# A change to a kernel

A Trainium2 kernel in raw Bass. Each change is traced through the code before it is run; then its result is given, and at the end why.

## The inputs

From the reference program:

~~~python
kernel_name = 'mk_pixart_seq_d1_seqx_r4_8f379d'
~~~

The reference program's inputs, by name, type and shape:

~~~text
x: float32 [8, 512, 256]
cond_1024: float32 [8, 256]
ctx_1024: float32 [8, 64, 256]
L0_xcond_ln_gamma: float32 [256]
L0_xcond_ln_beta: float32 [256]
L0_xcond_Wq: float32 [256, 256]
L0_xcond_Wk: float32 [256, 256]
L0_xcond_Wv: float32 [256, 256]
L0_xcond_router_W: float32 [768, 3]
L0_xcond_router_b: float32 [3]
L0_xcond_e_w1: float32 [3, 768, 512]
L0_xcond_e_b1: float32 [3, 512]
L0_xcond_e_w2: float32 [3, 512, 256]
L0_xcond_e_b2: float32 [3, 256]
L0_xcond_gate_w1: float32 [768, 256]
L0_xcond_gate_b1: float32 [256]
L0_xcond_gate_w2: float32 [256, 256]
L0_xcond_gate_b2: float32 [256]
L0_xcond_out_w: float32 [256, 256]
L0_xcond_out_b: float32 [256]
~~~

## The kernel

This version passes the check below. Parts that the changes do not touch are left out, as marked.

~~~python
from contextlib import ExitStack
import concourse.bass as bass
from concourse import mybir
F32 = mybir.dt.float32
F32R = mybir.dt.float32r
ALU = mybir.AluOpType
ACT = mybir.ActivationFunctionType
AX_X = mybir.AxisListType.X
PART = 128
LN_EPS = 1e-05
SPLIT_PASSES = ((0, 0), (0, 1), (1, 0))
HI, LO = 0, 1
def build(nc, x, cond, ctx, ln_gamma, ln_beta, Wq, Wk, Wv, router_W, router_b,
          e_w1, e_b1, e_w2, e_b2, gate_w1, gate_b1, gate_w2, gate_b2, out_w, out_b, out):
    B, T, H = x.shape
    NP = ctx.shape[1]
    E, _, R = e_w1.shape
    KC = H // PART
    NT = T // PART
    GB = H // PART
    EB = R // PART
    NB = GB + E * EB
    NCOL = NB * PART
    RP = 4
    NPAIR = B // 2
    assert 2 * NP == PART and B * NP == 512 and T == 512 and KC == 2
    FIRST = [0] + [GB + EB * e for e in range(E)]
    COUNT = [GB] + [EB] * E
    COLS = [slice(f * PART, (f + n) * PART) for f, n in zip(FIRST, COUNT)]
    NG = 1 + E
    GROUP_OF = [g for g in range(NG) for _ in range(COUNT[g])]
    STATS_SLOT = 8
    LAG = 2
    SLOTS = B * NB
    EARLY = 2
    es = ExitStack()
    with es:
        def sb(name, shape, dt=F32):
            return es.enter_context(nc.sbuf_tensor(name, shape, dt))
        def sem(name):
            return es.enter_context(nc.semaphore(name))
        XBUFS = 3
        xbuf = sb("xbuf", [PART, XBUFS, NT, H])
        w1n = sb("w1n", [PART, 2, KC, NCOL], F32R)
        VCOL = RP + NCOL
        VCOLS = [slice(RP + c.start if g else 0, RP + c.stop) for g, c in enumerate(COLS)]
        w1v = sb("w1v", [PART, KC, VCOL])
        STAGES = 3
# ... lines 49 to 54 left out
        SC = NP + RP
        qkr = sb("qkr", [PART, 2, KC, B, SC], F32R)
        vT = sb("vT", [PART, KC, B * NP])
        HRING = 3
# ... lines 59 to 74 left out
        NROWS = NB + 2 * KC + E * KC + B * KC
        rows = hf[0:NROWS, 0, 0:PART]
        gw2_raw = hf[:, 1, :].rearrange("p (k n) -> p k n", k=GB)
        cols = sb("cols", [PART, NROWS])
        C_B1, C_GAMMA, C_BETA = 0, NB, NB + KC
        C_B2 = C_BETA + KC
        C_COND = C_B2 + E * KC
        zb = sb("zb", [PART, NB, B])
        wr = sb("wr", [PART, 3 * KC, RP])
        rb_bc = sb("rb_bc", [8, E])
        lb = sb("lb", [8, RP])
        lb_diag = sb("lb_diag", [8, B, RP])
        lb_bc = sb("lb_bc", [PART, B, RP])
# ... lines 88 to 98 left out
        ph = sb("ph", [PART, 2, NT, RP])
        ctx_raw = work[:, 0:1024].rearrange("p (t h) -> p t h", t=4)
        pT = work[:, 1024:2048].rearrange("p (k n) -> p k n", k=KC)
        wkT = work[:, 2048:2560].rearrange("p (k n) -> p k n", k=KC)
        gT = work[:, 2560:3072].rearrange("p (k n) -> p k n", k=KC)
# ... lines 104 to 107 left out
        acc = work[:, 0:1024].rearrange("p (t h) -> p t h", t=NT)
        tg = work[:, 1024:2048].rearrange("p (t h) -> p t h", t=NT)
        bsum = work[:, 2048:3072].rearrange("p (t h) -> p t h", t=NT)
        btmp = work[:, 3072:3584].rearrange("p (i h) -> p i h", i=2)
        ow_raw = work[:, 3584:4096].rearrange("p (k n) -> p k n", k=KC)
        b2_bc = work[:, 4096:4096 + E * KC * PART].rearrange("p (c n) -> p c n", n=PART)
        ewT = work[:, 4096:5120].rearrange("p (k n) -> p k n", k=KC)
        bank = [es.enter_context(nc.psum_tensor(f"bank{i}", [PART, 512], F32)) for i in range(8)]
        PAIR_BANK = (7, 6, 7, 6)
        FIRST_PAIR_BANK = (3, 4)
        ZBIAS_BANK = (2, 5, 6, 7)
        ZB, AB, MB = (0, 1, 2), (3, 4, 5), (6, 7)
# ... lines 120 to 126 left out
        s_pool0 = sem("s_pool0")
        s_prep = sem("s_prep")
        s_pv = sem("s_pv")
# ... lines 130 to 139 left out
        s_xT, s_nf, s_nhi, s_nlo = sem("s_xT"), sem("s_nf"), sem("s_nhi"), sem("s_nlo")
# ... lines 141 to 148 left out
        s_acc = sem("s_acc")
        s_comb = sem("s_comb")
        s_tg = sem("s_tg")
        s_bs = sem("s_bs")
        s_y = sem("s_y")
        s_o = sem("s_o")
# ... lines 155 to 159 left out
        def stage_of(kind, g):
            u = staged.index((kind, g))
            return u % STAGES, (s_stage[u % STAGES], 16 * (u // STAGES + 1))
        FIRST_PLAN = {1: ["own_lg", "zb1", "b2o"], 2: ["ewT0", "split2"], 3: ["fold0"], 4: ["vwp2", "zb2"], 5: ["ewT1"],
                      6: ["xT", "split3"], 7: ["fold1"], 8: ["vwp3", "zb3"], 9: ["sc"], 10: ["ewT2"],
                      11: ["fold2"], 12: ["wt"], 13: ["lg"]}
        EVEN_PLAN = {0: ["xT"], 4: ["sc"], 7: ["wt"], 9: ["lg"]}
        ODD_PLAN = {0: ["xT"], 1: ["vwp0"], 2: ["sc"], 4: ["vwp1"], 5: ["wt"], 7: ["lg"], 8: ["vwp2"], 10: ["vwp3"]}
        def plan(engine, b, j, when):
# ... lines 169 to 171 left out
            for now in at.get(j, ()) if nxt < B else ():
                name = now.rstrip("0123456789")
                n = int(now[len(name):] or 0)
                args, pre, post = {
                    "xT": ((nxt,), {"act": ["nx_hi"], "dve": ["nx_full", "nx_lo"]}, {}),
                    "sc": ((nxt,), {"act": ["exp"], "dve": ["score_max"]}, {"dve": ["weights"]}),
                    "wt": ((nxt,), {"act": ["wT_copy"]}, {}),
# ... lines 179 to 187 left out
                if engine == "pe":
                    steps += [(name, *args)] if when == "pre" and name != "split" else []
                else:
                    steps += [(f, *args) for f in (pre if when == "pre" else post).get(engine, [])]
            if when == "post" and engine == "act" and j == GB + LAG:
                steps.append(("gate_tanh", b))
            if when == "post" and engine == "dve":
                if b == 0 and j in (1, 2):
                    steps.append(("stats" if j == 1 else "normalise", 1))
                if b + 2 < B and j in (STATS_SLOT, STATS_SLOT + 2):
                    steps.append(("stats" if j == STATS_SLOT else "normalise", b + 2))
            return steps
        def run_plan(steps, engine, b, j, when):
            for name, *args in plan(engine, b, j, when):
                steps[name](*args)
        PREP = {n: i + 1 for i, n in enumerate(
            ("wkT", "wqT", "pT0", "pT1", "gT", "vT0", "qk0", "cols", "qk1", "lb", "vT1", "lb_bc"))}
        PV = {n: i + 1 for i, n in enumerate(
            ("wkT", "pT0", "gT", "cols", "qk0", "qk1", "lb", "wr_lo", "lb_bc", "b2_bc"))}
        PA = {n: i + 1 for i, n in enumerate(("wqT", "pT1", "vT0", "qk0", "qk1", "vT1"))}
        def score_parts(half):
            return bank[MB[half]][:, 0:4 * SC].rearrange("p (t a n) -> p t a n", t=2, a=2)
        small = {"gate_b1": (C_B1, gate_b1.rearrange("(r c) -> r c", c=PART)),
                 "e_b1": (C_B1 + GB, e_b1.rearrange("e (i c) -> (e i) c", c=PART)),
                 "gamma": (C_GAMMA, ln_gamma.rearrange("(r c) -> r c", c=PART)),
                 "beta": (C_BETA, ln_beta.rearrange("(r c) -> r c", c=PART)),
                 "e_b2": (C_B2, e_b2.rearrange("e (i c) -> (e i) c", c=PART)),
                 "cond": (C_COND, cond.rearrange("b (i c) -> (b i) c", c=PART))}
        def load_rows(eng, name):
            first, src = small[name]
            eng.dma_start(rows[first:first + src.shape[0], :], src).then_inc(s_rows, 16)
        @blk.sync
        def _(sp):
            def load_x(b):
                sp.dma_start(xbuf[:, b % XBUFS, :, :], x[b].rearrange("(t p) h -> p t h", p=PART))\
                  .then_inc(s_x[b % XBUFS], 16)
            def first_layer(g, part):
                w = gate_w1 if g == 0 else e_w1[g - 1]
                return w[part * H:(part + 1) * H, :].rearrange("(k p) n -> p k n", p=PART)
            def load_w1v(g):
                sp.dma_start(w1v[:, :, RP + COLS[g].start:RP + COLS[g].stop], first_layer(g, 1)).then_inc(s_w1v[g], 16)
            def load_staged(kind, g):
                u = staged.index((kind, g))
# ... lines 231 to 238 left out
                if kind == "w2":
                    dst = stage[:, u % STAGES, :, :].rearrange("p k n -> p (k n)").rearrange(
                        "p (i h) -> p i h", h=H)
                    src = e_w2[g].rearrange("(i p) h -> p i h", p=PART)
                else:
                    dst = stage[:, u % STAGES, :, 0:COUNT[g] * PART]
                    src = first_layer(g, 0 if kind == "n" else 2)
                sp.dma_start(dst, src).then_inc(s_stage[u % STAGES], 16)
            def square(w):
                return w.rearrange("(k p) n -> p k n", p=PART)
            def load_vw(b, g):
                sp.wait_ge(s_plo, NG * (b // 2) + g + 1)
                sp.wait_ge(s_phi, NG * (b // 2) + g + 1)
                if b >= 1:
                    sp.wait_ge(s_z, NB * (b - 1) + FIRST[g] + COUNT[g])
                r = NP * (b % 2)
                for half in range(2):
                    sp.dma_start(vw[NP * half:NP * (half + 1), :, VCOLS[g]].bitcast(F32),
                                 vw_pair[r:r + NP, :, VCOLS[g]].bitcast(F32)).then_inc(s_dup[g], 16)
            sp.dma_start(wk_raw, square(Wk)).then_inc(s_wk, 16)
            sp.dma_start(wq_raw, square(Wq)).then_inc(s_wq, 16)
# ... lines 260 to 267 left out
            load_staged("n", 1)
            sp.wait_ge(s_prep, PREP["wqT"])
            sp.dma_start(ow_raw, square(out_w)).then_inc(s_ow, 16)
            load_x(1)
# ... lines 272 to 286 left out
            def store(b):
                for half in range(2):
                    sp.wait_ge(s_o, 2 * b + half + 1)
                    tiles = slice(2 * half, 2 * half + 2)
                    sp.dma_start(out[b].rearrange("(t p) h -> p t h", p=PART)[:, tiles, :],
                                 xbuf[:, b % XBUFS, tiles, :]).then_inc(s_out, 16)
            for b in range(B):
                for g in range(NG):
# ... lines 295 to 304 left out
        def _(pe):
            readers = {}
            def take(i, last_reader=None):
                if i in readers:
                    pe.wait_ge(*readers[i])
                readers[i] = last_reader
                return bank[i]
            def split_product(dst, pairs, first=True, last=True):
                n = len(pairs) * len(SPLIT_PASSES)
                i = 0
                for lhs, rhs in pairs:
                    for a, c in SPLIT_PASSES:
                        mm = pe.matmul(dst, lhs(a), rhs(c), start=first and i == 0, stop=last and i == n - 1)
                        i += 1
                return mm
            def x_transpose(b):
                pe.wait_ge(s_xhat, b + 1)
                for k in range(KC):
                    dst = take(MB[k], (s_nf, KC * b + k + 1))
                    for t in range(NT):
                        mm = pe.transpose(dst[:, t * PART:(t + 1) * PART], xhat[:, t, k * PART:(k + 1) * PART],
                                          ident[:, :])
                mm.then_inc(s_xT, 1)
            def nx_lhs(b, k, t):
                return lambda part: nx[:, b % 2, part, k, t * PART:(t + 1) * PART]
            def scores(b):
                pe.wait_ge(s_nlo, KC * (b + 1))
                pe.wait_ge(s_nhi, KC * (b + 1))
                for t in range(NT):
                    if t % 2 == 0:
                        dst = take(MB[t // 2], (s_s, 2 * b + t // 2 + 1))
                    o = dst[:, (t % 2) * 2 * SC:(t % 2 + 1) * 2 * SC]
                    for k in range(KC):
                        pe.matmul(o, nx_lhs(b, k, t)(HI), qkr[:, :, k, b, :], start=k == 0, stop=False,
                                  skip_group_check=True)
                        mm = pe.matmul(o[:, 0:SC], nx_lhs(b, k, t)(LO), qkr[:, HI, k, b, :], start=False,
                                       stop=k == KC - 1, skip_group_check=True)
                mm.then_inc(s_sc, 1)
            def w_transpose(b):
                pe.wait_ge(s_wc, b + 1)
                if b == 0:
                    pe.wait_ge(s_pool0, 4)
                dst = take(MB[1], (s_wT, b + 1))
                for t in range(NT):
                    mm = pe.transpose(dst[:, t * PART:(t + 1) * PART].bitcast(F32R),
                                      wcat[:, t, :, :].rearrange("p a n -> p (a n)"), ident_r[:, :])
                mm.then_inc(s_wt, 1)
            def logits(b):
                pe.wait_ge(s_wT, b + 1)
                pe.wait_ge(s_dup[0], 32 * (b + 1))
                dst = take(MB[1], (s_lgin, b + 1))
                for t in range(NT):
                    mm = pe.matmul(dst[:, 2 * t * RP:2 * (t + 1) * RP], wT[:, b % 2, t * PART:(t + 1) * PART],
                                   vw[:, :, 0:RP], start=True, stop=True)
                mm.then_inc(s_lg, 1)
            def pair_product(pair, g, dst=None):
                pe.wait_ge(s_w1v[g], 16)
                done = (s_plo, NG * pair + g + 1)
                dst = take(dst if dst is not None else PAIR_BANK[g], done)
                if g == 0 and pair == 0:
                    pe.wait_ge(s_pool0, 5)
                n = VCOLS[g].stop - VCOLS[g].start
                for k in range(KC):
                    mm = pe.matmul(dst[:, 0:n], vT[:, k, pair * PART:(pair + 1) * PART], w1v[:, k, VCOLS[g]],
                                   start=k == 0, stop=k == KC - 1)
                mm.then_inc(s_vwp, 1)
            def w2_transpose(e):
                i, arrived = stage_of("w2", e)
                pe.wait_ge(*arrived)
                raw = stage[:, i, :, :].rearrange("p k n -> p (k n)").rearrange("p (i h) -> p i h", h=H)
                for k in range(KC):
                    dst = take(MB[k], (s_ewc, KC * e + k + 1))
                    for i in range(EB):
                        mm = pe.transpose(dst[:, i * PART:(i + 1) * PART], raw[:, i, k * PART:(k + 1) * PART],
                                          ident[:, :])
                mm.then_inc(s_ewT, 1)
            def w2_fold(e):
                pe.wait_ge(s_ewc, KC * (e + 1))
                pe.wait_ge(s_ow, 16)
                for i in range(EB):
                    if i % 2 == 0:
                        dst = take(MB[i // 2], (s_flo, 2 * e + i // 2 + 1))
                    for k in range(KC):
                        mm = pe.matmul(dst[:, (i % 2) * H:(i % 2 + 1) * H], ewT[:, k, i * PART:(i + 1) * PART],
                                       ow_raw[:, k, :], start=k == 0, stop=k == KC - 1)
                    if i % 2 == 1:
                        mm.then_inc(s_fold, 1)
            def anchor_product(g):
                i, arrived = stage_of("c", g)
                pe.wait_ge(*arrived)
                dst = take(ZBIAS_BANK[g], (s_zb, g + 1))
                for c in range(COUNT[g]):
                    for k in range(KC):
                        mm = pe.matmul(dst[:, c * B:(c + 1) * B], stage[:, i, k, c * PART:(c + 1) * PART],
                                       cols[:, C_COND + k:C_COND + B * KC:KC], start=k == 0, stop=k == KC - 1)
                mm.then_inc(s_zbc, 1)
            def b2_product():
                pe.wait_ge(s_ow, 16)
                pe.wait_ge(s_pv, PV["b2_bc"])
                for e in range(E):
                    if e % 2 == 0:
                        dst = take(MB[e // 2], (s_b2o, e // 2 + 1))
                    for k in range(KC):
                        mm = pe.matmul(dst[:, (e % 2) * H:(e % 2 + 1) * H], b2_bc[:, e * KC + k, :],
                                       ow_raw[:, k, :], start=k == 0, stop=k == KC - 1)
                mm.then_inc(s_b2p, 1)
            steps = {"xT": x_transpose, "sc": scores, "wt": w_transpose, "lg": logits, "vwp": pair_product,
                     "ewT": w2_transpose, "fold": w2_fold, "zb": anchor_product, "b2o": b2_product, "own_lg": logits}
            done = 0
            def prep(name, mm):
                nonlocal done
                done += 1
                assert PREP[name] == done
                mm.then_inc(s_prep, 1)
            def product(name, i, reader, lhs, rhs, n=B * NP, m=PART):
                dst = take(i, reader)
                for k in range(KC):
                    mm = pe.matmul(dst[0:m, 0:n], lhs(k), rhs(k), start=k == 0, stop=k == KC - 1)
                prep(name, mm)
            def turn(name, i, reader, raw):
                dst = take(i, reader)
                for j in range(KC):
                    for k in range(KC):
                        mm = pe.transpose(dst[:, j * H + k * PART:j * H + (k + 1) * PART],
                                          raw[:, k, j * PART:(j + 1) * PART], ident[:, :])
                prep(name, mm)
            pe.wait_ge(s_pool0, 2)
            pe.wait_ge(s_wk, 16)
            turn("wkT", 0, (s_pv, PV["wkT"]), wk_raw)
            pe.wait_ge(s_wq, 16)
            turn("wqT", 1, (s_pa, PA["wqT"]), wq_raw)
            pe.wait_ge(s_ctx, 16)
            for k in range(KC):
                dst = take(2 + k, (s_pv, PV["pT0"]) if k == 0 else (s_pa, PA["pT1"]))
                for t in range(4):
                    mm = pe.transpose(dst[:, t * PART:(t + 1) * PART], ctx_raw[:, t, k * PART:(k + 1) * PART],
                                      ident[:, :])
                prep(f"pT{k}", mm)
            pe.wait_ge(s_pv, PV["wkT"])
            pe.wait_ge(s_pa, PA["wqT"])
            dst = take(4, (s_pv, PV["gT"]))
            for j in range(KC):
                for k in range(KC):
                    mm = pe.matmul(dst[:, j * H:(j + 1) * H], wkT[:, k, j * PART:(j + 1) * PART], wqT[:, k, :],
                                   start=k == 0, stop=k == KC - 1)
            prep("gT", mm)
            def values(j):
                product(f"vT{j}", 2 + j, (s_pa, PA[f"vT{j}"]), lambda k: wv_raw[:, k, j * PART:(j + 1) * PART],
                        lambda k: pT[:, k, :])
            pe.wait_ge(s_wv, 16)
            pe.wait_ge(s_pv, PV["pT0"])
            pe.wait_ge(s_pa, PA["pT1"])
            values(0)
            pe.wait_ge(s_pv, PV["gT"])
            for i in range(KC):
                product(f"qk{i}", i, (s_pv, PV[f"qk{i}"]),
                        lambda j: gT[:, j, i * PART:(i + 1) * PART], lambda j: pT[:, j, :])
                if i == 0:
                    pe.wait_ge(s_rows, 96)
                    prep("cols", pe.transpose(take(5, (s_pv, PV["cols"]))[:, 0:NROWS], rows,
                                              ident[0:NROWS, 0:NROWS]))
            x_transpose(0)
            pe.wait_ge(s_wr, 32)
            pe.wait_ge(s_pv, PV["cols"])
            product("lb", 5, (s_pv, PV["lb"]), lambda k: cols[:, C_COND + k:C_COND + B * KC:KC],
                    lambda k: wr[:, 2 * KC + k, :], n=RP, m=B)
            values(1)
            pe.wait_ge(s_pv, PV["lb"])
            prep("lb_bc", pe.matmul(take(5, (s_pv, PV["lb_bc"]))[:, 0:B * RP], ones8[:, :],
                                    lb_diag[:, :, :].rearrange("p b c -> p (b c)"), start=True, stop=True))
            pe.wait_ge(s_pv, PV["wr_lo"])
            scores(0)
            pe.wait_ge(s_pa, PA["vT1"])
            pair_product(0, 0, dst=FIRST_PAIR_BANK[0])
            pair_product(0, 1, dst=FIRST_PAIR_BANK[1])
            anchor_product(0)
            def first_layer_nx(s):
                b, j = divmod(s, NB)
                g = GROUP_OF[j]
                if b == 0 and j == FIRST[g]:
                    pe.wait_ge(s_w1hi, g + 1)
                    pe.wait_ge(s_w1lo, g + 1)
                if j == 0:
                    pe.wait_ge(s_nlo, KC * (b + 1))
                    pe.wait_ge(s_nhi, KC * (b + 1))
                dst = (bank[ZB[s % 3]] if s >= 3 else take(ZB[s % 3]))[:, :]
                block = slice(j * PART, (j + 1) * PART)
                split_product(dst, [(lambda part, k=k: w1n[:, part, k, block],
                                     lambda part, k=k: nx[:, b % 2, part, k, :]) for k in range(KC)], last=False)
            def first_layer_evidence(s):
                b, j = divmod(s, NB)
                g = GROUP_OF[j]
                if j == 0:
                    pe.wait_ge(s_wT, b + 1)
                if j == FIRST[g]:
                    pe.wait_ge(s_dup[g], 32 * (b + 1))
                for part in (HI, LO):
                    mm = pe.matmul(bank[ZB[s % 3]][:, :], vw[:, part, RP + j * PART:RP + (j + 1) * PART],
                                   wT[:, b % 2, :], start=False, stop=part == LO)
                mm.then_inc(s_z, 1)
            def second_layer(s):
# ... lines 506 to 508 left out
                pe.wait_ge(s_hlo, s + 1)
                if b == 0 and g == 0 and c == 0:
                    pe.wait_ge(s_gwhi, 1)
                    pe.wait_ge(s_gwlo, 1)
                if b == 0 and g > 0 and c % 2 == 0:
                    pe.wait_ge(s_flo, 2 * (g - 1) + c // 2 + 1)
                    pe.wait_ge(s_fhi, 2 * (g - 1) + c // 2 + 1)
                for half in range(2):
# ... lines 517 to 527 left out
                    if half == 0 and c == COUNT[g] - 1:
                        mm.then_inc(s_acc, 1)
                if c == COUNT[g] - 1:
                    mm.then_inc(s_acc, 1)
                else:
                    mm.then_inc(s_w2, 1)
# ... lines 534 to 548 left out
        def h_free(eng, s):
            b, j = divmod(s, NB)
            g = GROUP_OF[j]
            if j == FIRST[g] + COUNT[g] - 1:
                eng.wait_ge(s_acc, 2 * (NG * b + g + 1))
            else:
                eng.wait_ge(s_w2, s + 1 - (NG * b + g))
        @blk.scalar
        def _(act):
            for name in small:
                load_rows(act, name)
            def nx_hi(b):
                for k in range(KC):
                    act.wait_ge(s_nf, KC * b + k + 1)
                    if b >= 2 and k == 0:
                        act.wait_ge(s_z, NB * (b - 1))
                    act.copy(nx[:, b % 2, HI, k, :], nxf[:, k, :]).then_inc(s_nhi, 1)
            def exp(b):
                act.wait_ge(s_sc, b + 1)
                if b >= 1:
                    act.wait_ge(s_wc, b)
                for half in range(2):
                    act.copy(sm_e[:, 2 * half:2 * half + 2, :], score_parts(half)[:, :, 1, :]).then_inc(s_cross, 1)
                act.wait_ge(s_d, b + 1)
                act.activation(sm_e[:, :, 0:NP], sm_d[:, :, 0:NP], ACT.Exp, scale=H ** -0.5).then_inc(s_e, 1)
            def wT_copy(b):
                act.wait_ge(s_wt, b + 1)
                if b >= 2:
                    act.wait_ge(s_z, NB * (b - 1))
                act.copy(wT[:, b % 2, :], bank[MB[1]][:, :]).then_inc(s_wT, 1)
            def exp_router(b):
                act.wait_ge(s_d3, b + 1)
                act.activation(lge[:, :, 0:E], lgd[:, :, 0:E], ACT.Exp).then_inc(s_e3, 1)
            def pair_hi(pair, g, src=None):
                act.wait_ge(s_vwp, NG * pair + g + 1)
                if pair >= 1:
                    act.wait_ge(s_dup[g], 32 * 2 * pair)
                src = bank[src if src is not None else PAIR_BANK[g]]
                act.copy(vw_pair[:, HI, VCOLS[g]], src[:, 0:VCOLS[g].stop - VCOLS[g].start]).then_inc(s_phi, 1)
            def ew_copy(e):
                act.wait_ge(s_ewT, e + 1)
                if e >= 1:
                    act.wait_ge(s_fold, 2 * e)
                else:
                    act.wait_ge(s_b2p, 1)
                for k in range(KC):
                    act.copy(ewT[:, k, :], bank[MB[k]][:, :]).then_inc(s_ewc, 1)
            def fold_hi(e):
                for i in range(2):
                    act.wait_ge(s_fold, 2 * e + i + 1)
                    act.copy(w2[:, HI, e * EB + 2 * i:e * EB + 2 * i + 2, :].rearrange("p i h -> p (i h)"),
                             bank[MB[i]][:, :]).then_inc(s_fhi, 1)
            def gate_tanh(b):
                act.wait_ge(s_comb, 2 * (NG * b + 1))
                act.activation(tg, tg, ACT.Tanh, scale=0.5).then_inc(s_tg, 1)
            def w1_hi(g):
                i, arrived = stage_of("n", g)
                act.wait_ge(*arrived)
                act.copy(w1n[:, HI, :, COLS[g]], stage[:, i, :, 0:COUNT[g] * PART]).then_inc(s_w1hi, 1)
            steps = {"nx_hi": nx_hi, "exp": exp, "wT_copy": wT_copy, "exp_router": exp_router,
                     "pair_hi": pair_hi, "ew_copy": ew_copy, "fold_hi": fold_hi, "gate_tanh": gate_tanh,
                     "w1_hi": w1_hi}
            def prep(name, dst, i):
                act.wait_ge(s_prep, PREP[name])
                act.copy(dst, bank[i][:, :]).then_inc(s_pa, 1)
            prep("wqT", wqT.rearrange("p k n -> p (k n)"), 1)
            prep("pT1", pT[:, 1, :], 3)
            prep("vT0", vT[:, 0, :], 2)
            for i in range(KC):
                act.wait_ge(s_prep, PREP[f"qk{i}"])
                act.copy(qkr[:, HI, i, :, 0:NP], bank[i][:, :].rearrange("p (b n) -> p b n", b=B)).then_inc(s_pa, 1)
            nx_hi(0)
            prep("vT1", vT[:, 1, :], 3)
# ... lines 622 to 627 left out
            act.wait_ge(s_gw2, 16)
            act.copy(gw2[:, HI, :, :], gw2_raw).then_inc(s_gwhi, 1)
            for s in range(SLOTS):
                b, j = divmod(s, NB)
# ... lines 632 to 641 left out
                if s >= HRING:
                    h_free(act, s - HRING)
                act.activation(h[:, s % HRING, HI, :], z, ACT.Silu, bias=zb[:, j, b:b + 1]).then_inc(s_h, 1)
                run_plan(steps, "act", b, j, "post")
        @blk.vector
        def _(dve):
            chain = 0
            def link(ins):
                nonlocal chain
                chain += 1
                ins.then_inc(s_vc, 1)
                dve.wait_ge(s_vc, chain)
            def stats_of(b):
                dve.wait_ge(s_x[b % XBUFS], 16 * (b // XBUFS + 1))
                for t in range(NT):
                    ins = dve.bn_stats(stats[:, t, :], xbuf[:, b % XBUFS, t, :])
                link(ins)
                for t in range(NT):
                    ins = dve.bn_aggr(mv[:, t, :], stats[:, t, :])
                link(ins)
                if b >= 1:
                    dve.wait_ge(s_rstd, b)
                dve.tensor_scalar(ve[:, :], mv[:, :, 1], LN_EPS, None, ALU.add).then_inc(s_ve, 1)
            def normalise(b):
                dve.wait_ge(s_rstd, b + 1)
                if b >= 1:
                    dve.wait_ge(s_nhi, KC * b)
                    dve.wait_ge(s_nlo, KC * b)
                for t in range(NT):
                    ins = dve.tensor_scalar(xhat[:, t, :], xbuf[:, b % XBUFS, t, :], mv[:, t, 0:1],
                                            rstd[:, t:t + 1], ALU.subtract, ALU.mult)
                ins.then_inc(s_xhat, 1)
            def nx_full(b):
                dve.wait_ge(s_xT, b + 1)
                for k in range(KC):
                    dve.tensor_scalar(nxf[:, k, :], bank[MB[k]][:, :], cols[:, C_GAMMA + k:C_GAMMA + k + 1],
                                      cols[:, C_BETA + k:C_BETA + k + 1], ALU.mult, ALU.add).then_inc(s_nf, 1)
            def nx_lo(b):
                if b >= 2:
                    dve.wait_ge(s_z, NB * (b - 1))
                for k in range(KC):
                    dve.wait_ge(s_nhi, KC * b + k + 1)
                    dve.tensor_tensor(nx[:, b % 2, LO, k, :], nxf[:, k, :],
                                      nx[:, b % 2, HI, k, :].bitcast(F32), ALU.subtract).then_inc(s_nlo, 1)
            def over_last(v, n):
                return v.unsqueeze(2).broadcast_to([PART, NT, n])
            def score_max(b):
# ... lines 689 to 691 left out
                for half in range(2):
                    dve.wait_ge(s_cross, 2 * b + half + 1)
                    tiles = slice(2 * half, 2 * half + 2)
                    dve.tensor_tensor(sm_d[:, tiles, :], score_parts(half)[:, :, 0, :], sm_e[:, tiles, :],
                                      ALU.add).then_inc(s_s, 1)
                dve.wait_ge(s_s, 2 * b + 2)
                s = sm_d[:, :, 0:NP]
                dve.tensor_reduce(red[:, 0, :], s, AX_X, ALU.max).then_inc(s_max, 1)
                bias = lb_bc[:, b, :].unsqueeze(1).broadcast_to([PART, NT, RP])
                if b >= 1:
                    dve.wait_ge(s_lgin, b)
                dve.tensor_tensor(lgn[:, :, :], sm_d[:, :, NP:SC], bias, ALU.add).then_inc(s_lgn, 1)
                dve.wait_ge(s_max, b + 1)
                dve.tensor_tensor(s, s, over_last(red[:, 0, :], NP), ALU.subtract).then_inc(s_d, 1)
            def weights(b):
                dve.wait_ge(s_e, b + 1)
                link(dve.tensor_reduce(red[:, 1, :], sm_e[:, :, 0:NP], AX_X, ALU.add))
                link(dve.reciprocal(red[:, 2, :], red[:, 1, :]))
                link(dve.tensor_tensor(sm_d[:, :, 0:NP], sm_e[:, :, 0:NP], over_last(red[:, 2, :], NP), ALU.mult))
                if b >= 1:
                    dve.wait_ge(s_wt, b)
                link(dve.tensor_copy(wcat[:, :, HI, :], sm_d[:, :, 0:NP]))
                dve.tensor_tensor(wcat[:, :, LO, :], sm_d[:, :, 0:NP], wcat[:, :, HI, :].bitcast(F32),
                                  ALU.subtract).then_inc(s_wc, 1)
            def router_max(b):
                dve.wait_ge(s_lg, b + 1)
                dve.wait_ge(s_lgn, b + 1)
                src = bank[MB[1]][:, 0:NT * 2 * RP].rearrange("p (t a c) -> p t a c", t=NT, a=2)
                link(dve.tensor_tensor(lgn[:, :, :], src[:, :, LO, :], lgn[:, :, :], ALU.add))
                dve.tensor_tensor(lg[:, :, :], src[:, :, HI, :], lgn[:, :, :], ALU.add).then_inc(s_lgin, 1)
                dve.wait_ge(s_lgin, b + 1)
                link(dve.tensor_reduce(red3[:, 0, :], lg[:, :, 0:E], AX_X, ALU.max))
                if b >= 1:
                    dve.wait_ge(s_e3, b)
                dve.tensor_tensor(lgd[:, :, 0:E], lg[:, :, 0:E], over_last(red3[:, 0, :], E),
                                  ALU.subtract).then_inc(s_d3, 1)
            def router_prob(b):
                dve.wait_ge(s_e3, b + 1)
                link(dve.tensor_reduce(red3[:, 1, :], lge[:, :, 0:E], AX_X, ALU.add))
                link(dve.reciprocal(red3[:, 2, :], red3[:, 1, :]))
                link(dve.tensor_scalar(red3[:, 3, :], red3[:, 2, :], 0.5, None, ALU.mult))
                if b >= 2:
                    dve.wait_ge(s_bs, b - 1)
                dve.tensor_tensor(ph[:, b % 2, :, 0:E], lge[:, :, 0:E], over_last(red3[:, 3, :], E),
                                  ALU.mult).then_inc(s_ph, 1)
            def pair_lo(pair, g, src=None):
                dve.wait_ge(s_phi, NG * pair + g + 1)
                src = bank[src if src is not None else PAIR_BANK[g]]
                dve.tensor_tensor(vw_pair[:, LO, VCOLS[g]], src[:, 0:VCOLS[g].stop - VCOLS[g].start],
                                  vw_pair[:, HI, VCOLS[g]].bitcast(F32), ALU.subtract).then_inc(s_plo, 1)
            def fold_lo(e):
                for i in range(2):
                    dve.wait_ge(s_fhi, 2 * e + i + 1)
                    blocks = slice(e * EB + 2 * i, e * EB + 2 * i + 2)
                    dve.tensor_tensor(w2[:, LO, blocks, :].rearrange("p i h -> p (i h)"), bank[MB[i]][:, :],
                                      w2[:, HI, blocks, :].rearrange("p i h -> p (i h)").bitcast(F32),
                                      ALU.subtract).then_inc(s_flo, 1)
            def w1_lo(g):
                i, _ = stage_of("n", g)
                dve.wait_ge(s_w1hi, g + 1)
                dve.tensor_tensor(w1n[:, LO, :, COLS[g]], stage[:, i, :, 0:COUNT[g] * PART],
                                  w1n[:, HI, :, COLS[g]].bitcast(F32), ALU.subtract).then_inc(s_w1lo, 1)
            def z_bias(g):
                blocks = slice(FIRST[g], FIRST[g] + COUNT[g])
                dve.wait_ge(s_zbc, g + 1)
                dve.tensor_tensor(zb[:, blocks, :],
                                  bank[ZBIAS_BANK[g]][:, 0:COUNT[g] * B].rearrange("p (j b) -> p j b", b=B),
                                  cols[:, C_B1 + FIRST[g]:C_B1 + FIRST[g] + COUNT[g]].unsqueeze(2)
                                  .broadcast_to([PART, COUNT[g], B]), ALU.add).then_inc(s_zb, 1)
            def b2_out():
                dve.wait_ge(s_bc, 32)
                dve.wait_ge(s_b2p, 1)
                dve.tensor_tensor(b2o[:, 0:2, :], bank[MB[0]][:, :].rearrange("p (e h) -> p e h", e=2),
                                  outb_bc[:, :].unsqueeze(1).broadcast_to([PART, 2, H]), ALU.add).then_inc(s_b2o, 1)
                dve.tensor_tensor(b2o[:, 2, :], bank[MB[1]][:, 0:H], outb_bc[:, :], ALU.add).then_inc(s_b2o, 1)
            steps = {"stats": stats_of, "normalise": normalise, "nx_full": nx_full, "nx_lo": nx_lo,
                     "score_max": score_max, "weights": weights, "router_max": router_max,
                     "router_prob": router_prob, "pair_lo": pair_lo, "fold_lo": fold_lo, "w1_lo": w1_lo,
                     "z_bias": z_bias, "b2_out": b2_out}
            done = 0
            def prep(name, ins):
                nonlocal done
                done += 1
                assert PV[name] == done
                ins.then_inc(s_pv, 1)
            def prep_copy(name, dst, i, n=512):
                dve.wait_ge(s_prep, PREP[name])
                prep(name, dve.tensor_copy(dst, bank[i][:, 0:n]))
            dve.memset(ones8[:, :], 1.0)
            prep_copy("wkT", wkT.rearrange("p k n -> p (k n)"), 0)
            prep_copy("pT0", pT[:, 0, :], 2)
            prep_copy("gT", gT.rearrange("p k n -> p (k n)"), 4)
            stats_of(0)
            normalise(0)
            prep_copy("cols", cols[:, :], 5, NROWS)
            for i in range(KC):
                dve.wait_ge(s_pa, PA[f"qk{i}"])
                src = bank[i][:, :].rearrange("p (b n) -> p b n", b=B)
                prep(f"qk{i}", dve.tensor_tensor(qkr[:, LO, i, :, 0:NP], src, qkr[:, HI, i, :, 0:NP].bitcast(F32),
                                                 ALU.subtract))
            dve.wait_ge(s_wr, 32)
            dve.wait_ge(s_prep, PREP["lb"])
            link(dve.memset(lb[:, :], 0.0))
            link(dve.tensor_tensor(lb[:, 0:E], bank[5][0:8, 0:E], rb_bc[:, :], ALU.add))
            dve.wait_ge(s_pool0, 2)
            prep("lb", dve.tensor_tensor(lb_diag[:, :, :], ident[0:8, 0:B].unsqueeze(2).broadcast_to([8, B, RP]),
                                         lb[:, :].unsqueeze(1).broadcast_to([8, B, RP]), ALU.mult))
            nx_full(0)
            wr_nx = wr[:, 0:KC, :].unsqueeze(2).broadcast_to([PART, KC, B, RP])
            link(dve.tensor_copy(qkr[:, HI, :, :, NP:SC], wr_nx))
            prep("wr_lo", dve.tensor_tensor(qkr[:, LO, :, :, NP:SC], wr_nx, qkr[:, HI, :, :, NP:SC].bitcast(F32),
                                            ALU.subtract))
            nx_lo(0)
            prep_copy("lb_bc", lb_bc[:, :, :].rearrange("p b c -> p (b c)"), 5, B * RP)
            w1_lo(0)
            dve.wait_ge(s_pv, PV["lb_bc"])
            score_max(0)
            pair_lo(0, 0, src=FIRST_PAIR_BANK[0])
            weights(0)
            z_bias(0)
            pair_lo(0, 1, src=FIRST_PAIR_BANK[1])
            prep("b2_bc", dve.tensor_copy(b2_bc, cols[:, C_B2:C_B2 + E * KC].unsqueeze(2)
                                          .broadcast_to([PART, E * KC, PART])))
            w1_lo(1)
            dve.wait_ge(s_gwhi, 1)
            dve.tensor_tensor(gw2[:, LO, :, :], gw2_raw, gw2[:, HI, :, :].bitcast(F32), ALU.subtract)\
               .then_inc(s_gwlo, 1)
            def combine(b, g, half):
                u = 2 * (NG * b + g) + half
                tiles = slice(2 * half, 2 * half + 2)
                dve.wait_ge(s_acc, u + 1)
                src = bank[AB[u % 3]][:, :].rearrange("p (i h) -> p i h", i=2)
                if g == 0:
                    if b >= 1:
                        dve.wait_ge(s_y, 2 * b)
                    dve.tensor_tensor(tg[:, tiles, :], src, gb2_bc[:, :].unsqueeze(1)
                                      .broadcast_to([PART, 2, H]), ALU.add).then_inc(s_comb, 1)
                    return
                if g == 1 and half == 0:
                    dve.wait_ge(s_bs, b + 1)
                    if b >= 1:
                        dve.wait_ge(s_o, 2 * b)
                if g > 1:
                    dve.wait_ge(s_comb, u - 1)
                for i in range(2):
                    t = 2 * half + i
                    ins = dve.scalar_tensor_tensor(acc[:, t, :], src[:, i, :], ph[:, b % 2, t, g - 1:g],
                                                   (bsum if g == 1 else acc)[:, t, :], ALU.mult, ALU.add)
                ins.then_inc(s_comb, 1)
            def gated(b, half):
                tiles = slice(2 * half, 2 * half + 2)
                dve.wait_ge(s_tg, b + 1)
                dve.wait_ge(s_comb, 2 * NG * (b + 1) - 1 + half)
                dve.scalar_tensor_tensor(acc[:, tiles, :], tg[:, tiles, :], 1.0, acc[:, tiles, :],
                                         ALU.add, ALU.mult).then_inc(s_y, 1)
                if b == B - 1:
                    dve.wait_ge(s_y, 2 * b + half + 1)
                    xt = xbuf[:, b % XBUFS, tiles, :]
                    dve.tensor_tensor(xt, xt, acc[:, tiles, :], ALU.add).then_inc(s_o, 1)
            for s in range(SLOTS + LAG):
                b, j = divmod(s, NB)
                if s < SLOTS:
                    run_plan(steps, "dve", b, j, "pre")
                    dve.wait_ge(s_h, 2 * (s + 1))
                    if s >= HRING:
                        h_free(dve, s - HRING)
                    dve.tensor_tensor(h[:, s % HRING, LO, :], hf[:, s % 2, :],
                                      h[:, s % HRING, HI, :].bitcast(F32), ALU.subtract).then_inc(s_hlo, 1)
                if s >= LAG:
                    b2, j2 = divmod(s - LAG, NB)
                    g = GROUP_OF[j2]
                    if j2 == FIRST[g] + COUNT[g] - 1:
                        for half in range(2):
                            combine(b2, g, half)
                            if g == NG - 1:
                                gated(b2, half)
                if s < SLOTS:
                    run_plan(steps, "dve", b, j, "post")
        @blk.gpsimd
        def _(pool):
            chain = 0
            def link(ins):
                nonlocal chain
                chain += 1
                ins.then_inc(s_gc, 1)
                pool.wait_ge(s_gc, chain)
            def reciprocal_std(b):
                pool.wait_ge(s_ve, b + 1)
                if b >= 1:
                    pool.wait_ge(s_xhat, b)
                pool.tensor_tensor(rstd[:, :], ve[:, :], minus_half[:, :], ALU.pow).then_inc(s_rstd, 1)
            def bias_sum(b):
                pool.wait_ge(s_ph, b + 1)
                pool.wait_ge(s_b2o, 2)
                if b >= 1:
                    pool.wait_ge(s_comb, 2 * (NG * (b - 1) + 2))
                for t in range(NT):
                    p = ph[:, b % 2, t, :]
                    pool.tensor_scalar(bsum[:, t, :], b2o[:, 0, :], p[:, 0:1], 0.0, ALU.mult, ALU.add)
                    for e in (1, 2):
                        ins = pool.tensor_scalar(btmp[:, e - 1, :], b2o[:, e, :], p[:, e:e + 1], 0.0,
                                                 ALU.mult, ALU.add)
                    link(ins)
                    link(pool.tensor_tensor(bsum[:, t, :], bsum[:, t, :], btmp[:, 0, :], ALU.add))
                    ins = pool.tensor_tensor(bsum[:, t, :], bsum[:, t, :], btmp[:, 1, :], ALU.add)
                    if t < NT - 1:
                        link(ins)
                ins.then_inc(s_bs, 1)
            pool.memset(minus_half[:, :], -0.5)
            pool.memset(ident[:, :], 0.0).then_inc(s_pool0, 1)
            pool.wait_ge(s_pool0, 1)
            pool.affine_select(out=ident[:, :], in_=ident[:, :], compare_op=ALU.not_equal, fill=1.0, base=0,
                               pattern=[[-1, PART]], channel_multiplier=1).then_inc(s_pool0, 1)
            pool.memset(wr[:, :, :], 0.0).then_inc(s_pool0, 1)
            pool.wait_ge(s_pool0, 3)
            pool.dma_start(wr[:, :, 0:E], router_W.rearrange("(k p) e -> p k e", p=PART)).then_inc(s_wr, 16)
            pool.dma_start(rb_bc[:, :], router_b.partition_broadcast(8)).then_inc(s_wr, 16)
            pool.dma_start(gw2_raw, gate_w2.rearrange("(k p) n -> p k n", p=PART)).then_inc(s_gw2, 16)
            pool.dma_start(outb_bc[:, :], out_b.partition_broadcast(PART)).then_inc(s_bc, 16)
            pool.dma_start(gb2_bc[:, :], gate_b2.partition_broadcast(PART)).then_inc(s_bc, 16)
            pool.tensor_copy(ident_r[:, :], ident[:, :]).then_inc(s_pool0, 1)
            pool.wait_ge(s_wr, 32)
            pool.tensor_copy(w1v[:, :, 0:RP], wr[:, KC:2 * KC, :]).then_inc(s_pool0, 1)
            reciprocal_std(0)
            reciprocal_std(1)
            bias_sum(0)
            for b in range(B):
                for half in range(2 if b >= 1 else 0):
                    pool.wait_ge(s_y, 2 * (b - 1) + half + 1)
                    tiles = slice(2 * half, 2 * half + 2)
                    xt = xbuf[:, (b - 1) % XBUFS, tiles, :]
                    pool.tensor_tensor(xt, xt, acc[:, tiles, :], ALU.add).then_inc(s_o, 1)
                if b + 2 < B:
                    reciprocal_std(b + 2)
                if b + 1 < B:
                    bias_sum(b + 1)
_INS = ["x", "cond_1024", "ctx_1024", "L0_xcond_ln_gamma", "L0_xcond_ln_beta", "L0_xcond_Wq", "L0_xcond_Wk",
        "L0_xcond_Wv", "L0_xcond_router_W", "L0_xcond_router_b", "L0_xcond_e_w1", "L0_xcond_e_b1",
        "L0_xcond_e_w2", "L0_xcond_e_b2", "L0_xcond_gate_w1", "L0_xcond_gate_b1", "L0_xcond_gate_w2",
        "L0_xcond_gate_b2", "L0_xcond_out_w", "L0_xcond_out_b"]
def kernel(**inputs):
    import numpy as _np
    import concourse.bacc as _bacc
# ... lines 935 to 938 left out
    for name in _INS:
        a = _np.ascontiguousarray(inputs[name])
        arrays[f"in_{name}_dram"] = a
        args.append(nc.dram_tensor(f"in_{name}_dram", a.shape, _mybir.dt.from_np(a.dtype), kind="ExternalInput").ap())
    shape = tuple(inputs["x"].shape)
    args.append(nc.dram_tensor("out_0_dram", shape, _mybir.dt.float32, kind="ExternalOutput").ap())
# ... lines 945 to 948 left out
~~~

## The check

Each version is built for the chip and then run in the instruction-level simulator with its race detector on. The run must end, and the outputs must be finite and agree with the reference within bounds. A version can fail by a data race, a semaphore race, a deadlock, NaN or inf, wrong values, a read of memory that it has not written, or a refusal by the build. The simulator fills memory that was never written with NaN and refuses most reads of bytes that still belong to an earlier tile. The race detector takes semaphore waits and drains, with what follows from them, as order. Queue order serves between TensorE's matmuls and transposes, except in the row-tile case below; on another engine it does not order a compute instruction's write after an earlier compute instruction's read, whatever the distance. It also counts as data races, when nothing orders them, two engines on one PSUM bank and 32-partition quadrant, reads included; two matmuls from different row tiles of one tiling mode into one bank and quadrant; and two Pool instructions in which different Q7 cores both read or both write the same 16 partitions, the cores being counted from each operand's start partition. A wait on an engine's compute instruction covers its earlier compute instructions. Most reads of SBUF or PSUM bytes last written under another tensor's name are refused, padding included.

## Change 1, to the kernel above

~~~diff
--- before.py
+++ after.py
@@ -203,7 +203,7 @@
         PREP = {n: i + 1 for i, n in enumerate(
             ("wkT", "wqT", "pT0", "pT1", "gT", "vT0", "qk0", "cols", "qk1", "lb", "vT1", "lb_bc"))}
         PV = {n: i + 1 for i, n in enumerate(
-            ("wkT", "pT0", "gT", "cols", "qk0", "qk1", "lb", "wr_lo", "lb_bc", "b2_bc"))}
+            ("wkT", "pT0", "gT", "cols", "qk0", "qk1", "lb", "lb_bc"))}
         PA = {n: i + 1 for i, n in enumerate(("wqT", "pT1", "vT0", "qk0", "qk1", "vT1"))}
         def score_parts(half):
             return bank[MB[half]][:, 0:4 * SC].rearrange("p (t a n) -> p t a n", t=2, a=2)
@@ -400,7 +400,7 @@
                 mm.then_inc(s_zbc, 1)
             def b2_product():
                 pe.wait_ge(s_ow, 16)
-                pe.wait_ge(s_pv, PV["b2_bc"])
+                pe.wait_ge(s_pool0, 8)
                 for e in range(E):
                     if e % 2 == 0:
                         dst = take(MB[e // 2], (s_b2o, e // 2 + 1))
@@ -463,7 +463,7 @@
                     pe.wait_ge(s_rows, 96)
                     prep("cols", pe.transpose(take(5, (s_pv, PV["cols"]))[:, 0:NROWS], rows,
                                               ident[0:NROWS, 0:NROWS]))
-            x_transpose(0)
+                    x_transpose(0)
             pe.wait_ge(s_wr, 32)
             pe.wait_ge(s_pv, PV["cols"])
             product("lb", 5, (s_pv, PV["lb"]), lambda k: cols[:, C_COND + k:C_COND + B * KC:KC],
@@ -472,7 +472,8 @@
             pe.wait_ge(s_pv, PV["lb"])
             prep("lb_bc", pe.matmul(take(5, (s_pv, PV["lb_bc"]))[:, 0:B * RP], ones8[:, :],
                                     lb_diag[:, :, :].rearrange("p b c -> p (b c)"), start=True, stop=True))
-            pe.wait_ge(s_pv, PV["wr_lo"])
+            pe.wait_ge(s_pv, PV["qk1"])
+            pe.wait_ge(s_pool0, 7)
             scores(0)
             pe.wait_ge(s_pa, PA["vT1"])
             pair_product(0, 0, dst=FIRST_PAIR_BANK[0])
@@ -780,10 +781,11 @@
             dve.memset(ones8[:, :], 1.0)
             prep_copy("wkT", wkT.rearrange("p k n -> p (k n)"), 0)
             prep_copy("pT0", pT[:, 0, :], 2)
+            stats_of(0)
             prep_copy("gT", gT.rearrange("p k n -> p (k n)"), 4)
-            stats_of(0)
             normalise(0)
             prep_copy("cols", cols[:, :], 5, NROWS)
+            nx_full(0)
             for i in range(KC):
                 dve.wait_ge(s_pa, PA[f"qk{i}"])
                 src = bank[i][:, :].rearrange("p (b n) -> p b n", b=B)
@@ -796,11 +798,6 @@
             dve.wait_ge(s_pool0, 2)
             prep("lb", dve.tensor_tensor(lb_diag[:, :, :], ident[0:8, 0:B].unsqueeze(2).broadcast_to([8, B, RP]),
                                          lb[:, :].unsqueeze(1).broadcast_to([8, B, RP]), ALU.mult))
-            nx_full(0)
-            wr_nx = wr[:, 0:KC, :].unsqueeze(2).broadcast_to([PART, KC, B, RP])
-            link(dve.tensor_copy(qkr[:, HI, :, :, NP:SC], wr_nx))
-            prep("wr_lo", dve.tensor_tensor(qkr[:, LO, :, :, NP:SC], wr_nx, qkr[:, HI, :, :, NP:SC].bitcast(F32),
-                                            ALU.subtract))
             nx_lo(0)
             prep_copy("lb_bc", lb_bc[:, :, :].rearrange("p b c -> p (b c)"), 5, B * RP)
             w1_lo(0)
@@ -810,8 +807,6 @@
             weights(0)
             z_bias(0)
             pair_lo(0, 1, src=FIRST_PAIR_BANK[1])
-            prep("b2_bc", dve.tensor_copy(b2_bc, cols[:, C_B2:C_B2 + E * KC].unsqueeze(2)
-                                          .broadcast_to([PART, E * KC, PART])))
             w1_lo(1)
             dve.wait_ge(s_gwhi, 1)
             dve.tensor_tensor(gw2[:, LO, :, :], gw2_raw, gw2[:, HI, :, :].bitcast(F32), ALU.subtract)\
@@ -844,10 +839,27 @@
                 dve.wait_ge(s_comb, 2 * NG * (b + 1) - 1 + half)
                 dve.scalar_tensor_tensor(acc[:, tiles, :], tg[:, tiles, :], 1.0, acc[:, tiles, :],
                                          ALU.add, ALU.mult).then_inc(s_y, 1)
-                if b == B - 1:
-                    dve.wait_ge(s_y, 2 * b + half + 1)
-                    xt = xbuf[:, b % XBUFS, tiles, :]
-                    dve.tensor_tensor(xt, xt, acc[:, tiles, :], ALU.add).then_inc(s_o, 1)
+            def all_but_last(half):
+                b = B - 1
+                tiles = slice(2 * half, 2 * half + 2)
+                dve.wait_ge(s_tg, b + 1)
+                dve.wait_ge(s_comb, 2 * (NG * b + NG - 1) - 1 + half)
+                link(dve.scalar_tensor_tensor(acc[:, tiles, :], tg[:, tiles, :], 1.0, acc[:, tiles, :],
+                                              ALU.add, ALU.mult))
+                xt = xbuf[:, b % XBUFS, tiles, :]
+                dve.tensor_tensor(xt, xt, acc[:, tiles, :], ALU.add)
+                link(dve.scalar_tensor_tensor(bsum[:, tiles, :], tg[:, tiles, :], 1.0,
+                                              ph[:, b % 2, tiles, E - 1:E].broadcast_to([PART, 2, H]),
+                                              ALU.add, ALU.mult))
+            def last_expert(half):
+                b = B - 1
+                u = 2 * (NG * b + NG - 1) + half
+                tiles = slice(2 * half, 2 * half + 2)
+                dve.wait_ge(s_acc, u + 1)
+                src = bank[AB[u % 3]][:, :].rearrange("p (i h) -> p i h", i=2)
+                link(dve.tensor_tensor(acc[:, tiles, :], src, bsum[:, tiles, :], ALU.mult))
+                xt = xbuf[:, b % XBUFS, tiles, :]
+                dve.tensor_tensor(xt, xt, acc[:, tiles, :], ALU.add).then_inc(s_o, 1)
             for s in range(SLOTS + LAG):
                 b, j = divmod(s, NB)
                 if s < SLOTS:
@@ -862,9 +874,14 @@
                     g = GROUP_OF[j2]
                     if j2 == FIRST[g] + COUNT[g] - 1:
                         for half in range(2):
+                            if b2 == B - 1 and g == NG - 1:
+                                last_expert(half)
+                                continue
                             combine(b2, g, half)
                             if g == NG - 1:
                                 gated(b2, half)
+                            if b2 == B - 1 and g == NG - 2:
+                                all_but_last(half)
                 if s < SLOTS:
                     run_plan(steps, "dve", b, j, "post")
         @blk.gpsimd
@@ -912,7 +929,16 @@
             pool.tensor_copy(ident_r[:, :], ident[:, :]).then_inc(s_pool0, 1)
             pool.wait_ge(s_wr, 32)
             pool.tensor_copy(w1v[:, :, 0:RP], wr[:, KC:2 * KC, :]).then_inc(s_pool0, 1)
+            wr_nx = wr[:, 0:KC, :].unsqueeze(2).broadcast_to([PART, KC, B, RP])
+            pool.tensor_copy(qkr[:, HI, :, :, NP:SC], wr_nx).then_inc(s_pool0, 1)
+            pool.wait_ge(s_pool0, 6)
+            pool.tensor_tensor(qkr[:, LO, :, :, NP:SC], wr_nx, qkr[:, HI, :, :, NP:SC].bitcast(F32),
+                               ALU.subtract).then_inc(s_pool0, 1)
             reciprocal_std(0)
+            pool.wait_ge(s_pv, PV["cols"])
+            pool.wait_ge(s_prep, PREP["gT"])
+            pool.tensor_copy(b2_bc, cols[:, C_B2:C_B2 + E * KC].unsqueeze(2)
+                             .broadcast_to([PART, E * KC, PART])).then_inc(s_pool0, 1)
             reciprocal_std(1)
             bias_sum(0)
             for b in range(B):
~~~

### Trace

1. The diff, hunk by hunk.
- `PV` drops `wr_lo` and `b2_bc`, so `s_pv` now ends at `lb_bc` = 8.
- `b2_product` waits for `s_pool0` 8 instead of `s_pv`.
- `x_transpose(0)` moves on PE from after the qk loop to between `cols` and `qk1` (banks 6 and 7).
- `scores(0)` waits for `s_pv` `qk1` and `s_pool0` 7.
- On DVE, `stats_of(0)` goes before the gT copy, and `nx_full(0)` goes directly behind `prep_copy("cols", ...)`.
- The router columns of `qkr` and the `b2_bc` copy leave DVE.
- The final batch's tail becomes `all_but_last` and `last_expert` (`acc`, `bsum`, `xbuf`, `s_o`).
- Pool gains the two `qkr` writes, two waits and the `b2_bc` copy.

2. Counts. DVE preps run wkT 1, pT0 2, gT 3, cols 4, qk0 5, qk1 6, lb 7, lb_bc 8, as the new tuple says. The PE order is still cols 8, qk1 9, because `x_transpose` calls no `prep`; its assert holds. Pool increments `s_pool0` for ident 1, affine 2, wr 3, ident_r 4, w1v 5, qkr HI 6, qkr LO 7, b2_bc 8. The waits for 7 and 8 name the right instructions.

3. Can the moved `x_transpose(0)` lock up? It waits for `s_xhat` 1, from `normalise(0)`, which needs `s_rstd` 1 from Pool. Pool's `reciprocal_std(0)` needs `s_ve` 1, from `stats_of(0)`. Before it, Pool waits only for router DMAs and its own `s_pool0` 6. On DVE `normalise(0)` stands before the cols copy, so it waits for nothing that PE does later. `nx_full(0)` then waits for `s_xT` 1, which PE gives before `qk1`. No cycle shows in the printed lines. The issue point of `load_x(0)` is among omitted lines.

4. Who orders `cols` before `nx_full(0)`? The DVE stream is now:
`prep_copy("cols", cols[:, :], 5, NROWS)`, writing `cols` and incrementing `s_pv` to 4;
`dve.wait_ge(s_xT, b + 1)`, value 1;
`dve.tensor_scalar(nxf[:, k, :], bank[MB[k]][:, :], cols[:, C_GAMMA + k:C_GAMMA + k + 1], cols[:, C_BETA + k:...])`.
For k = 0 the pointer scalars are `cols` columns NB and NB + KC, which the preceding DVE instruction writes. There is no `link` and no wait for `s_pv` 4 between them. Formerly the `lb` block's `link` calls stood between, and a wait on a later DVE instruction covered the cols copy.

5. Does `s_xT` imply that the copy has finished? PE's path to it is a wait for `s_pv` gT (3), qk0 on bank 0, a wait for `s_rows` 96, and the cols transpose into bank 5, whose prep makes `s_prep` 8. Then come `pe.wait_ge(s_xhat, b + 1)` with 1 and `take(MB[k], ...)` for banks 6 and 7. `take` waits only where `readers` has an entry; banks 6 and 7 have none yet. The entry `(s_pv, PV["cols"])` belongs to bank 5 and is met first at the `lb` product, after `x_transpose(0)`. `s_xhat` 1 comes from `normalise(0)`, issued before the copy. So `s_xT` can reach 1 with the copy unfinished: `s_prep` 8 starts the copy while PE carries on into the transposes.

6. Could DVE queue order serve? The Trainium skill's VectorE page says the DRAIN does not make a same-engine read-after-write safe, and reports a per-partition scalar operand written by the previous op as read stale in every trial. One intervening DVE op removes that on the chip, but here none stands before k = 0. The check takes semaphore waits and drains as order, and neither exists here. The suspicion stands as an unordered write and read of `cols`.

7. The same test for `stats_of(0)`: bn_stats, bn_aggr and `ve` are separated by `link`, and `normalise(0)` reads `mv` behind `s_rstd` 1, which follows `s_ve`. That closes.

8. `qkr` on Pool. HI is written and `pool.wait_ge(s_pool0, 6)` precedes LO, which reads HI. Columns NP:SC are disjoint from the 0:NP written by ACT and DVE. `wr` is complete behind `s_wr` 32. All operands are in SBUF. `scores(0)` waits for 7, and its `s_nhi` wait covers ACT's earlier qk copies. Closed.

9. `b2_bc` on Pool. It reads `cols` behind `s_pv` 4, so this reader is ordered. It writes `work[:, 4096:4864]`; what that range overlays earlier is in omitted lines, and `s_prep` gT covers the PE reads up to that product. `ewT` over the same columns is written by `ew_copy(0)` after `s_b2p` 1. The next Pool op, `reciprocal_std(1)`, touches other buffers.

10. The tail, with NG = 4 and E = 3 (`b2o[:, 2, :]` is the last). `all_but_last(half)` waits for `s_comb` at 2(4b + 3) - 1 + half, exactly the count after combine g = 2 for that half. The first link orders `acc` before the `xt` add; the second, on the `bsum` write, also covers the `xt` add before it. `last_expert` overwrites `acc` only after that. The old readers of `bsum`, the g = 1 combines, are covered by the `s_comb` wait. Pool's last `bias_sum` is covered by `s_bs` at g = 1.

11. The algebra: x + (tanh + 1)·acc after two experts, plus src·(tanh + 1)·ph for the third, equals the old result up to rounding. `last_expert` does not increment `s_comb`; no printed wait needs those final two. `s_o` for batch B - 1 follows the g = 1 wait for `s_o` 2b, so Pool's increments come first. Closed.

12. Weighing. One fault is found: `nx_full(0)` reads gamma and beta from `cols` directly behind the DVE copy that writes them, with only `s_xT` between, and that carries nothing about the copy. It is missing on every schedule and comes in the preparation phase, before anything in the tail. Stale scalars could also yield NaN, but the unordered access itself is the first thing to be reported. The forecast is a data race on `cols`.

Verdict before the run: it fails with a data race (chance of passing: 8 in 100).

### Result

The version failed with a data race.

~~~text
RaceCondition: Single-core race (core 0)
READ(cols) without proper synchronization with prior op WRITE(cols) which is DVE instruction #18, but this READ is only synchronized with DVE instructions through #17.
Prior Instruction I-4192 : DVE TensorCopy wait:S[s_prep]>=8 out=[dt.float32@cols_set:[[40, 128], [1, 40]]] in=[dt.float32@bank5_set:[[512, 128], [1, 40]]]  update:S[s_pv]++1
Current Instruction I-4194 : DVE TensorScalarPtr wait:S[s_xT]>=1 out=[dt.float32@xw_set:[[1024, 128], [1, 512]]] in=[dt.float32@bank6_set:[[512, 128], [1, 512]], dt.float32@cols_set+14:[[40, 128], [1, 1]], dt.float32@cols_set+16:[[40, 128], [1, 1]]] op0=AluOpType.mult reverse0=False op1=AluOpType.add reverse1=False apply_transpose=False is_tensor_scalar_addr=False is_scalar_tensor_tensor=False is_tensor_tensor_scan=False negate_second_output=False  update:S[s_nf]++1
~~~

## Trying a fix

Steps 4 to 6 of the trace found this fault: I-4192 is the `cols` copy, DVE instruction #18, and I-4194 is the first `tensor_scalar` of `nx_full(0)`, reading columns 14 and 16, ordered only through #17. A wait for `s_pv` at 4 on DVE supplies the missing completion.

~~~diff
--- before.py
+++ after.py
@@ -786,4 +786,5 @@
             normalise(0)
             prep_copy("cols", cols[:, :], 5, NROWS)
+            dve.wait_ge(s_pv, PV["cols"])
             nx_full(0)
             for i in range(KC):
~~~

`s_pv` reaches 4 only when the copy completes, so both reads of gamma and beta, for k = 0 and k = 1, follow the write. No count changes. The copy waits for `s_prep` 8, which PE gives without needing anything later from DVE, so no cycle arises. The remaining risk is a hidden second fault, likeliest at the `b2_bc` write on Pool, whose earlier overlays stand in left-out lines; the printed tail closes. Chance of passing: 82 in 100.

The patched version passed the check.

The pass confirms that the added wait for `s_pv` 4 cures the fault; the patched version was not run on a chip. It puts no order on other engines and keeps every part of the change; DVE now starts `nx_full(0)` only after the copy has completed. The run shows no race at `b2_bc`, the doubt in the forecast, which rested on left-out lines. No other printed place needs the same mend.

## Why change 1 failed

The deciding rule is stated by the check: semaphore waits and drains count as order, and a place in the DVE queue does not show that an earlier write is complete. The Trainium skill's VectorE page agrees for a scalar operand written by the previous op. In the passing kernel the `link` waits of the `lb` block protected the read. On a chip the eight transposes before `s_xT` may give the copy time to land, but nothing guarantees it.

The trace in hindsight. The forecast was right. Steps 4 and 5 decided it and hold. Step 1 miscounts when it says that Pool gains "two waits": the diff adds three, for `s_pool0` 6, `s_pv` 4 and `s_prep` 5. The verdict does not turn on this. Step 3 has a false detail, that before `reciprocal_std(0)` "Pool waits only for router DMAs and its own `s_pool0` 6". The printed code also has `pool.wait_ge(s_pool0, 1)` and `pool.wait_ge(s_pool0, 3)`. Both are met by Pool's own earlier instructions, so its finding of no cycle stands. Steps 3 and 9 rested partly on left-out lines, the issue of `load_x(0)` and the earlier overlays of `work`, and said so. The pass of the patched version settles those doubts for the check, and agrees with the trace on the Pool writes of `qkr` and the new tail.

To carry over. When a VectorE instruction reads what an earlier VectorE instruction writes, check that a wait or a drain covers the producer's completion; a wait on a later compute instruction of that engine also covers it. A semaphore returned by another engine counts only if its chain passes through the completion of the producer or of a later compute instruction or drain on the producer's engine.
